# A change to a kernel

A Trainium2 kernel in raw Bass. Each change is traced through the code before it is run; then its result is given, and at the end why.

## The inputs

The reference program's inputs, by name, type and shape:

~~~text
x: float32 [32, 128, 128]
cond_1024: float32 [32, 128]
L0_cond_weight: float32 [128, 128]
L1_cond_conv_b: float32 [128]
L1_cond_Wp: float32 [128, 128]
L1_cond_bp: float32 [128]
L1_cond_Ws: float32 [128, 64]
L1_cond_bs: float32 [64]
L1_cond_A_log: float32 [64]
L1_cond_dt_log: float32 [64]
L1_cond_Wo: float32 [64, 128]
L1_cond_bo: float32 [128]
L2_cond_W: float32 [128, 256]
L2_cond_b: float32 [128]
L2_cond_alpha: float32 [128]
L3_cond_Wxz: float32 [128, 128]
L3_cond_bxz: float32 [128]
L3_cond_Whz: float32 [128, 128]
L3_cond_bhz: float32 [128]
L3_cond_Wxr: float32 [128, 128]
L3_cond_bxr: float32 [128]
L3_cond_Whr: float32 [128, 128]
L3_cond_bhr: float32 [128]
L3_cond_Wxh: float32 [128, 128]
L3_cond_bxh: float32 [128]
L3_cond_Whh: float32 [128, 128]
L3_cond_bhh: float32 [128]
L3_cond_Whq: float32 [128, 128]
L3_cond_bhq: float32 [128]
~~~

## The kernel

This version passes the check below. Parts that the changes do not touch are left out, as marked.

~~~python
import concourse.bass as bass
from concourse import mybir
from contextlib import ExitStack
BATCH = 32
TIME = 128
CH = 128
N_STATE = 64
COLS = TIME * BATCH
STEPS = 4
CHUNK = STEPS * BATCH
CHUNKS = TIME // STEPS
BANK = 512
SLABS = COLS // BANK
BLOCK = 32
WINDOWS = TIME // BLOCK
WCOLS = BLOCK * BATCH
GROUPS = CH // BLOCK
ROWLEN = 2 * BLOCK
HALF_B = BATCH // 2
HALF_T = TIME // 2
FIRST_WEIGHTS = 4
LEAD = 6
EPS = 1e-8
WEIGHTS = ["l0", "ws", "wp_b", "wp_c", "wo", "l2_h", "l2_z",
           "hr", "hz", "hh", "xr", "xz", "xh", "hq"]
VECTORS = ["conv_b", "bp_b", "bp_c", "bs", "bo", "a_log", "dt_log", "l2_b", "alpha",
           "bxr", "bhr", "bxz", "bhz", "bxh", "bhh"]
def build(nc, x, cond, weights, vectors, bhq, out):
    f32 = mybir.dt.float32
    ACT = mybir.ActivationFunctionType
    ALU = mybir.AluOpType
    ctx = ExitStack()
    with ctx:
        def sb(name, shape):
            return ctx.enter_context(nc.sbuf_tensor(name, shape, f32))
        def sem(name):
            return ctx.enter_context(nc.semaphore(name))
        x_nat = sb("x_nat", [128, CHUNKS, CH])
        xT = sb("xT", [CH, COLS])
        xs = sb("xs", [CH, COLS])
# ... lines 41 to 45 left out
        log_in = sb("log_in", [128, TIME * HALF_B + 2])
# ... lines 47 to 60 left out
        condT = sb("condT", [CH, BATCH])
# ... lines 62 to 65 left out
        dmod = sb("dmod", [CH, BATCH])
        filt = sb("filt", [CH, ROWLEN])
        filt_end = sb("filt_end", [1, ROWLEN])
        ident = sb("ident", [128, 128])
        flip = sb("flip", [BATCH, BATCH])
        ones = sb("ones", [128, BANK])
        proj_b = sb("proj_b", [128, 2])
        dt_a = sb("dt_a", [128, 2])
        leak = sb("leak", [CH, 1])
        gbias = sb("gbias", [CH, 3])
        dbias = sb("dbias", [CH, 4, CH])
        half = sb("half", [128, 1])
        warm = sb("warm", [128, 1])
        halved = sb("halved", [CH, 2, CH])
        r_sb = sb("r_sb", [CH, BATCH])
        z_sb = sb("z_sb", [CH, BATCH])
        q_sb = sb("q_sb", [CH, BATCH])
        zh_sb = sb("zh_sb", [CH, BATCH])
        omz_sb = sb("omz_sb", [CH, BATCH])
        cand_sb = sb("cand_sb", [CH, BATCH])
        new_sb = sb("new_sb", [CH, BATCH])
        hid = sb("hid", [CH, 2, STEPS, BATCH])
# ... lines 88 to 90 left out
        h2 = sb("h2", [CH, 2, STEPS, BATCH])
        x3 = sb("x3", [CH, 2, CHUNK])
        y_sb = sb("y_sb", [128, 2, CH])
        filt_dram = nc.dram_tensor("filt_dram", [(CH + 1) * ROWLEN], f32, kind="Internal")
        ps = ctx.enter_context(nc.psum_tensor("ps", [128, 8, BANK], f32))
# ... lines 96 to 100 left out
        SMALL = 7
        PROJ_B = 2
        BANK_U = [4, 5, 6, 7]
        BANK_B = [4, 5, 0, 1]
        BANK_C = [6, 7, 2, 3]
        BANK_Y = [(4, 5), (0, 1), (1, 3), (5, 7)]
        def w(name):
            return w_sb[:, WEIGHTS.index(name), :]
        def vec(name):
            k = VECTORS.index(name)
            return v_sb[:, k:k + 1]
        dt = soft[:, TIME * HALF_B + 1:TIME * HALF_B + 2]
        SOFT_AD = slice(TIME * HALF_B, TIME * HALF_B + 2)
        ZERO_DVE = 12
        XS_DVE = 4
        ADD_POOL = 2
        def wait_x1(engine, j):
            if j == 0:
                engine.wait_ge(x1_pool_done, ADD_POOL)
            else:
                engine.wait_ge(x1_done, 2 * (j + 1) - ADD_POOL)
        def win(j):
            return slice(j * BANK, (j + 1) * BANK)
        def bcast(t, n):
            return t[:, :].rearrange("p (o b) -> p o b", o=1).to_broadcast([CH, n, BATCH])
        def tb(t, lo, n):
            return t[:, lo:lo + n].rearrange("p (t b) -> p t b", b=BATCH)
# ... lines 128 to 135 left out
        ys_done, sq_done = sem("ys_done"), sem("sq_done")
        norm_mm, norm_in, norm_root, norm_step = (
            sem(n) for n in ("norm_mm", "norm_in", "norm_root", "norm_step"))
        x_turned, xT_done, xs_done, xs_pool_done, l0_mm, l0_scaled, x1_done, x1_pool_done = (
            sem(n) for n in ("x_turned", "xT_done", "xs_done", "xs_pool_done", "l0_mm", "l0_scaled", "x1_done",
                             "x1_pool_done"))
        win_done, conv_mm, conv_done = sem("win_done"), sem("conv_mm"), sem("conv_done")
        pb_mm, pb_done = sem("pb_mm"), sem("pb_done")
        relu_done, abs_done, tanh_done, log_done, soft_done = (
            sem(n) for n in ("relu_done", "abs_done", "tanh_done", "log_done", "soft_done"))
        decay_step, ad_relu, ad_abs, ad_tanh, ad_log = (
            sem(n) for n in ("decay_step", "ad_relu", "ad_abs", "ad_tanh", "ad_log"))
        u_mm, b_mm, c_mm, u_done = sem("u_mm"), sem("b_mm"), sem("c_mm"), sem("u_done")
        c_done = sem("c_done")
        carry_done = sem("carry_done")
        drive_done, scan_done, gated_done, y_mm, x2_done = (
            sem(n) for n in ("drive_done", "scan_done", "gated_done", "y_mm", "x2_done"))
        vec_done = sem("vec_done")
        pre_g, pre_sig, pre_gx, pre_s, pre_h = (
            sem(n) for n in ("pre_g", "pre_sig", "pre_gx", "pre_s", "pre_h"))
        r_ready, z_ready, c_ready, g_ready = (
# ... lines 157 to 159 left out
        q_done, zh_done, omz_done, new_done, hid_done, gx_done, s_done = (
            sem(n) for n in ("q_done", "zh_done", "omz_done", "new_done", "hid_done", "gx_done",
                             "s_done"))
# ... lines 163 to 167 left out
        def _(sp_eng):
            sp_eng.dma_start(cond_nat[:, :], cond).then_inc(ld_cond, 16)
            x_v = x.rearrange("b (c s) d -> s b c d", s=STEPS)
            hc = CHUNKS // 2
            def load_x(half):
                for s in range(STEPS):
                    sp_eng.dma_start(x_nat[s * BATCH:(s + 1) * BATCH, half * hc:(half + 1) * hc, :],
                                     x_v[s, :, half * hc:(half + 1) * hc, :]).then_inc(ld_x[half], 16)
            load_x(0)
            sp_eng.wait_ge(filt_done, 2)
            sp_eng.dma_start(filt_dram[0:CH * ROWLEN].rearrange("(d m) -> d m", m=ROWLEN),
                             filt[:, :]).then_inc(st_filt, 16)
            sp_eng.dma_start(filt_dram[CH * ROWLEN:(CH + 1) * ROWLEN].rearrange("(o m) -> o m", o=1),
                             filt_end[:, :]).then_inc(st_filt, 16)
            load_x(1)
            sp_eng.dma_start(w_sb[:, 1:FIRST_WEIGHTS, :],
                             weights[:, 1:FIRST_WEIGHTS, :]).then_inc(ld_w, 16)
            sp_eng.wait_ge(st_filt, 32)
            sp_eng.wait_ge(toep_zero_dve, 1)
            sp_eng.wait_ge(toep_zero_pool, 1)
            for g in range(GROUPS):
                src = bass.AP(filt_dram, g * BLOCK * ROWLEN,
                              [[1, BLOCK], [ROWLEN, BLOCK], [BLOCK, 2], [1, BLOCK]])
                rows = slice(g * BLOCK, (g + 1) * BLOCK)
                sp_eng.dma_start(toep[rows, :, :, rows], src).then_inc(ld_toep, 16)
            sp_eng.dma_start(w_sb[:, FIRST_WEIGHTS:, :],
                             weights[:, FIRST_WEIGHTS:, :]).then_inc(ld_w_rest, 16)
            sp_eng.dma_start(bhq_rows[:, :], bhq.rearrange("(o n) -> o n", o=1)
                             .to_broadcast([128, CH])).then_inc(ld_bhq, 16)
            def send(pair, par, c):
                sp_eng.wait_ge(y_done, c + 1)
                sp_eng.dma_start(out_v[bass.ds(c, 1), :, :, :].rearrange("o s b d -> (o s) b d"),
                                 y_sb[:, par, :]).then_inc(out_sent[par], 16)
            with sp_eng.Fori(0, CHUNKS // 2) as pair:
                send(pair, 0, pair * 2)
                send(pair, 1, pair * 2 + 1)
            for par in range(2):
                sp_eng.wait_ge(out_sent[par], 16 * (CHUNKS // 2 + par))
        @block.gpsimd
        def _(pool):
            nc.gpsimd.memset(ident[:, :], 0.0).then_inc(const_ready, 1)
            nc.gpsimd.memset(flip[:, :], 0.0).then_inc(const_ready, 1)
            pool.wait_ge(const_ready, 2)
            nc.gpsimd.affine_select(out=ident[:, :], in_=ident[:, :], compare_op=ALU.not_equal,
                                    fill=1.0, base=0, pattern=[[-1, 128]],
                                    channel_multiplier=1).then_inc(const_ready, 1)
            nc.gpsimd.affine_select(out=flip[:, :], in_=flip[:, :], compare_op=ALU.not_equal,
                                    fill=1.0, base=1 - BATCH, pattern=[[1, BATCH]],
                                    channel_multiplier=1).then_inc(const_ready, 1)
            nc.gpsimd.memset(ones[:, :], 1.0).then_inc(const_ready, 1)
            nc.gpsimd.memset(filt[:, :], 0.0).then_inc(const_ready, 1)
            nc.gpsimd.memset(filt_end[:, :], 0.0).then_inc(const_ready, 1)
            nc.gpsimd.memset(half[:, :], 0.5).then_inc(const_ready, 1)
            nc.gpsimd.memset(decay_t[:, :, :], 1.0).then_inc(const_ready, 1)
            pool.wait_ge(const_ready, 9)
            nc.gpsimd.memset(decay_t[:, :, 0:1], 0.0).then_inc(const_ready, 1)
            nc.gpsimd.memset(toep[:, ZERO_DVE:, :, :], 0.0).then_inc(toep_zero_pool, 1)
            for q in range(ADD_POOL):
                cols = slice(q * BANK, (q + 1) * BANK)
                pool.wait_ge(l0_scaled, q + 1)
                nc.gpsimd.tensor_tensor(x1[:, cols], x1[:, cols], xT[:, cols],
                                        ALU.add).then_inc(x1_pool_done, 1)
            pool.wait_ge(ys_done, 2)
            for q in range(XS_DVE, SLABS):
                pool.wait_ge(xT_done, q + 1)
                nc.gpsimd.tensor_tensor(tb(xs, q * BANK, BANK), tb(xT, q * BANK, BANK),
                                        bcast(ysT, BANK // BATCH), ALU.mult).then_inc(xs_pool_done, 1)
        @block.scalar
        def _(act):
            act.dma_start(w_sb[:, 0, :], weights[:, 0, :]).then_inc(ld_w0, 16)
            act.dma_start(v_sb[:, :], vectors).then_inc(ld_v, 16)
            act.wait_ge(norm_in, 1)
            nc.scalar.activation(norm[:, 1, :], norm[:, 0, :], ACT.Sqrt).then_inc(norm_root, 1)
            k_log = VECTORS.index("a_log")
            log_pair = v_sb[:, k_log:k_log + 2]
            def decay_parts():
                nc.scalar.activation(soft[:, SOFT_AD], log_pair, ACT.Relu).then_inc(ad_relu, 1)
                nc.scalar.activation(log_in[:, SOFT_AD], log_pair, ACT.Abs).then_inc(ad_abs, 1)
                act.wait_ge(ad_abs, 1)
                nc.scalar.activation(log_in[:, SOFT_AD], log_in[:, SOFT_AD], ACT.Tanh,
                                     scale=0.5).then_inc(ad_tanh, 1)
                act.wait_ge(ad_tanh, 1)
                nc.scalar.activation(log_in[:, SOFT_AD], log_in[:, SOFT_AD], ACT.Ln,
                                     scale=0.5, bias=half[:, 0:1]).then_inc(ad_log, 1)
                nc.scalar.activation(warm[:, :], half[:, :], ACT.Tanh)
            def copy_u(j):
                act.wait_ge(u_mm, j + 1)
                nc.scalar.activation(u_sb[:, win(j)], ps[:, BANK_U[j], :], ACT.Identity,
                                     bias=vec("bs")).then_inc(u_done, 1)
            act.wait_ge(const_ready, 8)
            act.wait_ge(ld_v, 16)
            for q in range(SLABS):
                act.wait_ge(x_turned, q + 1)
                nc.scalar.activation(xT[:, q * BANK:(q + 1) * BANK], ps[:, q % 2, :],
                                     ACT.Copy).then_inc(xT_done, 1)
                if q == SLABS // 2 + 2:
                    copy_u(0)
            for j in range(1, WINDOWS):
                copy_u(j)
            decay_parts()
            def absolute(j):
                act.wait_ge(b_mm, j + 1)
                nc.scalar.activation(log_in[:, win(j)], ps[:, BANK_B[j], :], ACT.Abs,
                                     bias=proj_b[:, 0:1]).then_inc(abs_done, 1)
            def tanh_b(j):
                act.wait_ge(abs_done, j + 1)
                nc.scalar.activation(log_in[:, win(j)], log_in[:, win(j)], ACT.Tanh,
                                     scale=0.5).then_inc(tanh_done, 1)
            def log_b(j):
                act.wait_ge(tanh_done, j + 1)
                nc.scalar.activation(log_in[:, win(j)], log_in[:, win(j)], ACT.Ln,
                                     scale=0.5, bias=half[:, 0:1]).then_inc(log_done, 1)
            def tanh_c(j):
                act.wait_ge(c_mm, j + 1)
                nc.scalar.activation(gate_c[:, j * BLOCK:(j + 1) * BLOCK, :], ps[:, BANK_C[j], :]
                                     .rearrange("p (t b) -> p t b", b=HALF_B), ACT.Tanh,
                                     bias=proj_b[:, 1:2]).then_inc(c_done, 1)
            def lead_step(t):
                act.wait_ge(pre_g, t + 1)
                nc.scalar.activation(g_sb[:, :], ps_g[:, (t % STEPS) * BATCH:(t % STEPS + 1) * BATCH],
                                     ACT.Tanh, scale=0.5).then_inc(pre_sig, 1)
                act.wait_ge(pre_s, t + 1)
                nc.scalar.activation(h2[:, t // STEPS % 2, t % STEPS, :], s_sb[:, :],
                                     ACT.Tanh, scale=0.5).then_inc(pre_h, 1)
            act.wait_ge(pb_done, 2)
            for h in range(2):
                for j in (2 * h, 2 * h + 1):
                    absolute(j)
                    tanh_b(j)
                if h == 1:
                    tanh_c(2)
                    tanh_c(3)
                log_b(2 * h)
                log_b(2 * h + 1)
                if h == 0:
                    tanh_c(0)
                    tanh_c(1)
            for t in range(LEAD):
                lead_step(t)
            def step(n, k8, l2):
                par, k = k8 // STEPS, k8 % STEPS
                here = slice(k * BATCH, (k + 1) * BATCH)
                par2, k2 = (k8 + LEAD) // STEPS % 2, (k8 + LEAD) % STEPS
                act.wait_ge(r_ready, n)
                nc.scalar.activation(r_sb[:, :], ps_r[par][:, here], ACT.Tanh,
                                     scale=0.5).then_inc(r_sig, 1)
                act.wait_ge(z_ready, n)
                nc.scalar.activation(z_sb[:, :], ps_z[par][:, here], ACT.Tanh,
                                     scale=0.5).then_inc(z_sig, 1)
                if l2:
                    act.wait_ge(g_ready, n)
                    nc.scalar.activation(g_sb[:, :], ps_g[:, k2 * BATCH:(k2 + 1) * BATCH],
                                         ACT.Tanh, scale=0.5).then_inc(g_sig, 1)
                act.wait_ge(c_ready, n)
                nc.scalar.activation(cand_sb[:, :], ps_c[par][:, here], ACT.Tanh).then_inc(c_tanh, 1)
                if l2:
                    act.wait_ge(s_done, n)
                    nc.scalar.activation(h2[:, par2, k2, :], s_sb[:, :], ACT.Tanh,
                                         scale=0.5).then_inc(h2_done, 1)
            pairs = CHUNKS // 2
            with act.Fori(0, pairs - 1) as pair:
                for k8 in range(2 * STEPS):
                    step(pair * (2 * STEPS) + (k8 + 1), k8, True)
            for k8 in range(2 * STEPS):
                step((pairs - 1) * 2 * STEPS + k8 + 1, k8, k8 < 2 * STEPS - LEAD)
        @block.vector
        def _(dve):
            nc.vector.memset(toep[:, 0:ZERO_DVE, :, :], 0.0).then_inc(toep_zero_dve, 1)
            dve.wait_ge(cond_turned, 2)
            dve.wait_ge(const_ready, 7)
            nc.vector.tensor_copy(filt[:, BLOCK - 1:2 * BLOCK - 1],
                                  ps[:, SMALL, BATCH:2 * BATCH]).then_inc(filt_done, 2)
            nc.vector.tensor_copy(condT[:, :], ps[:, SMALL, 0:BATCH]).then_inc(ys_done, 1)
            nc.vector.tensor_scalar(ysT[:, :], ps[:, SMALL, 0:BATCH], float(CH) ** -0.5, None,
                                    ALU.mult).then_inc(ys_done, 1)
            dve.wait_ge(ys_done, 2)
            nc.vector.tensor_tensor(ys_sq[:, :], ysT[:, :], ysT[:, :], ALU.mult).then_inc(sq_done, 1)
            dve.wait_ge(ld_w0, 16)
            nc.vector.tensor_tensor(w0_sq[:, :], w("l0"), w("l0"), ALU.mult).then_inc(sq_done, 1)
            dve.wait_ge(norm_mm, 1)
            nc.vector.tensor_scalar(norm[:, 0, :], ps[:, SMALL, 2 * BATCH:3 * BATCH], EPS, None,
# ... lines 349 to 375 left out
            def window(j):
                wait_x1(dve, j)
                nc.vector.transpose(
                    x1_win[:, :, j, :].rearrange("p d b -> p b d"),
                    tb(x1, j * WCOLS, WCOLS)[:, ::-1, :].rearrange("p t b -> p b t")
                ).then_inc(win_done, 1)
            def scale_x(q):
                dve.wait_ge(xT_done, q + 1)
                nc.vector.tensor_tensor(tb(xs, q * BANK, BANK), tb(xT, q * BANK, BANK),
                                        bcast(ysT, slab_t), ALU.mult).then_inc(xs_done, 1)
# ... lines 386 to 396 left out
            dve.wait_ge(ld_v, 16)
            dve.wait_ge(pb_mm, 2)
            nc.vector.tensor_tensor(proj_b[:, 0:1], ps[:, PROJ_B, 0:1], vec("bp_b"),
                                    ALU.add).then_inc(pb_done, 1)
            nc.vector.tensor_tensor(proj_b[:, 1:2], ps[:, PROJ_B, 1:2], vec("bp_c"),
                                    ALU.add).then_inc(pb_done, 1)
            dve.wait_ge(const_ready, 10)
            nc.vector.tensor_scalar(leak[:, :], vec("alpha"), -2.0, 2.0, ALU.mult,
                                    ALU.add).then_inc(vec_done, 1)
            for k, gate in enumerate(("r", "z", "h")):
                nc.vector.tensor_tensor(gbias[:, k:k + 1], vec("bx" + gate), vec("bh" + gate),
                                        ALU.add).then_inc(vec_done, 1)
            dve.wait_ge(vec_done, 4)
            for k in range(3):
                nc.vector.tensor_scalar(dbias[:, k, :], ident[:, :], gbias[:, k:k + 1], None,
                                        ALU.mult).then_inc(vec_done, 1)
            nc.vector.tensor_scalar(dbias[:, 3, :], ident[:, :], vec("l2_b"), None,
                                    ALU.mult).then_inc(vec_done, 1)
            def turn_back(j):
                dve.wait_ge(conv_mm, 1)
                src = ps[:, :, :].rearrange("p a (m j b) -> p j b (a m)", j=WINDOWS, b=BATCH)
                nc.vector.transpose(tb(conv, j * WCOLS, WCOLS).rearrange("p t b -> p b t"),
                                    src[:, j, :, :]).then_inc(conv_done, 1)
            def relu_b(j):
                dve.wait_ge(abs_done, j + 1)
                nc.vector.tensor_scalar(soft[:, win(j)], ps[:, BANK_B[j], :], proj_b[:, 0:1], 0.0,
                                        ALU.add, ALU.max).then_inc(relu_done, 1)
            def half_cols(j):
                return slice(j % 2 * BLOCK, (j % 2 + 1) * BLOCK)
            def soft_window(j):
                dve.wait_ge(log_done, j + 1)
                dve.wait_ge(relu_done, j + 1)
                nc.vector.tensor_tensor(soft[:, win(j)], soft[:, win(j)], log_in[:, win(j)],
                                        ALU.subtract).then_inc(soft_done, 1)
            def drive_window(j):
                dve.wait_ge(soft_done, j + 2)
                dve.wait_ge(u_done, j + 1)
                nc.vector.tensor_tensor(
                    drive[:, j // 2, :, half_cols(j)].rearrange("p b t -> p t b"),
                    u_sb[:, win(j)].rearrange("p (t b) -> p t b", b=HALF_B),
                    soft[:, win(j)].rearrange("p (t b) -> p t b", b=HALF_B),
                    ALU.mult).then_inc(drive_done, 1)
            def scan(h):
                dve.wait_ge(drive_done, 2 * (h + 1))
                if h == 1:
                    nc.vector.scalar_tensor_tensor(
                        out=drive[:, 1, :, 0:1], in0=state[:, 0, :, HALF_T - 1:HALF_T],
                        scalar=dt_a[:, 1:2], in1=drive[:, 1, :, 0:1],
                        op0=ALU.mult, op1=ALU.add).then_inc(carry_done, 1)
                    dve.wait_ge(carry_done, 1)
                nc.vector.tensor_tensor_scan(state[:, h, :, :].rearrange("p b t -> p (b t)"),
                                             decay_t[:, :, :].rearrange("p b t -> p (b t)"),
                                             drive[:, h, :, :].rearrange("p b t -> p (b t)"),
                                             0.0, ALU.mult, ALU.add).then_inc(scan_done, 1)
            def gate_window(j):
                dve.wait_ge(c_done, j + 1)
                dve.wait_ge(scan_done, j // 2 + 1)
                nc.vector.scalar_tensor_tensor(
                    out=gated[:, j * BLOCK:(j + 1) * BLOCK, :],
                    in0=state[:, j // 2, :, half_cols(j)].rearrange("p b t -> p t b"),
                    scalar=dt, in1=gate_c[:, j * BLOCK:(j + 1) * BLOCK, :],
                    op0=ALU.mult, op1=ALU.mult).then_inc(gated_done, 1)
            def x2_window(j):
                dve.wait_ge(y_mm, j + 1)
                for hb in range(2):
                    cols = slice(hb * HALF_B, (hb + 1) * HALF_B)
                    nc.vector.scalar_tensor_tensor(
                        out=tb(x2, j * WCOLS, WCOLS)[:, :, cols],
                        in0=ps[:, BANK_Y[j][hb], :].rearrange("p (t b) -> p t b", b=HALF_B),
                        scalar=vec("bo"), in1=tb(x1, j * WCOLS, WCOLS)[:, :, cols],
                        op0=ALU.add, op1=ALU.add).then_inc(x2_done, 1)
            def lead_step(t):
                dve.wait_ge(pre_sig, t + 1)
                nc.vector.scalar_tensor_tensor(
                    out=gx_sb[:, :], in0=g_sb[:, :], scalar=1.0, in1=x2[:, t * BATCH:(t + 1) * BATCH],
                    op0=ALU.add, op1=ALU.mult).then_inc(pre_gx, 1)
                dve.wait_ge(pre_gx, t + 1)
                nc.vector.scalar_tensor_tensor(
                    out=s_sb[:, :], in0=h2[:, (t - 1) // STEPS % 2, (t - 1) % STEPS, :],
                    scalar=leak[:, :], in1=gx_sb[:, :], op0=ALU.mult, op1=ALU.add
                ).then_inc(pre_s, 1)
                if t % STEPS == STEPS - 1:
                    c = t // STEPS
                    dve.wait_ge(pre_h, t + 2)
                    nc.vector.tensor_tensor(x3[:, c % 2, :], x2[:, c * CHUNK:(c + 1) * CHUNK],
                                            h2[:, c % 2, :, :].rearrange("p s b -> p (s b)"),
                                            ALU.add).then_inc(x3_done, 1)
            dve.wait_ge(ld_w_rest, 16)
            for k, name in enumerate(("hr", "hh")):
                nc.vector.tensor_scalar(halved[:, k, :], w(name), 0.5, None,
                                        ALU.mult).then_inc(vec_done, 1)
            dve.wait_ge(ad_log, 1)
            nc.vector.tensor_tensor(soft[:, SOFT_AD], soft[:, SOFT_AD], log_in[:, SOFT_AD],
                                    ALU.subtract).then_inc(soft_done, 1)
            dve.wait_ge(soft_done, 1)
            nc.vector.tensor_tensor(dt_a[:, 0:1], soft[:, SOFT_AD.start:SOFT_AD.start + 1], dt,
                                    ALU.mult).then_inc(decay_step, 1)
            dve.wait_ge(decay_step, 1)
            nc.vector.tensor_scalar(dt_a[:, 1:2], dt_a[:, 0:1], -1.0, 1.0, ALU.mult,
                                    ALU.add).then_inc(decay_step, 1)
            dve.wait_ge(decay_step, 2)
            nc.vector.tensor_scalar(decay_t[:, :, :], decay_t[:, :, :], dt_a[:, 1:2], None,
                                    ALU.mult).then_inc(decay_step, 1)
            dve.wait_ge(pb_done, 2)
            dve.wait_ge(decay_step, 3)
            for j in range(WINDOWS):
                turn_back(j)
            relu_b(0)
            relu_b(1)
            soft_window(0)
            drive_window(0)
            soft_window(1)
            drive_window(1)
            scan(0)
            gate_window(0)
            gate_window(1)
            dve.wait_ge(ys_done, 2)
            nc.vector.tensor_copy(h2[:, 1, STEPS - 1, :], condT[:, :]).then_inc(pre_h, 1)
            nc.vector.tensor_copy(hid[:, 1, STEPS - 1, :], condT[:, :]).then_inc(hid_done, 1)
            relu_b(2)
            relu_b(3)
            x2_window(0)
            soft_window(2)
            x2_window(1)
            dve.wait_ge(pre_h, 1)
            dve.wait_ge(x2_done, 2)
            lead_step(0)
            drive_window(2)
            lead_step(1)
            soft_window(3)
            drive_window(3)
            lead_step(2)
            scan(1)
            lead_step(3)
            gate_window(2)
            gate_window(3)
            lead_step(4)
            x2_window(2)
            lead_step(5)
            x2_window(3)
            dve.wait_ge(x2_done, 2 * WINDOWS)
            dve.wait_ge(ld_bhq, 16)
            nc.vector.memset(y_sb[:, 1, :], 0.0).then_inc(out_sent[1], 16)
            def send_y(c, par, sent):
                if not isinstance(sent, int) or sent > 0:
                    dve.wait_ge(out_sent[par], sent)
                dve.wait_ge(y_ready, c + 1)
                nc.vector.tensor_tensor(y_sb[:, par, :], ps_y, bhq_rows[:, :],
                                        ALU.add).then_inc(y_done, 1)
            def step(n, t_off, k8, l2, out_chunk, out_count):
                par, k = k8 // STEPS, k8 % STEPS
                prev = hid[:, (k8 - 1) // STEPS % 2, (k8 - 1) % STEPS, :]
                t2 = k8 + LEAD
                par2, k2 = t2 // STEPS % 2, t2 % STEPS
                prev2 = h2[:, (t2 - 1) // STEPS % 2, (t2 - 1) % STEPS, :]
                dve.wait_ge(r_sig, n)
                dve.wait_ge(hid_done, n)
                nc.vector.scalar_tensor_tensor(out=q_sb[:, :], in0=r_sb[:, :], scalar=1.0, in1=prev,
                                               op0=ALU.add, op1=ALU.mult).then_inc(q_done, 1)
                dve.wait_ge(z_sig, n)
                nc.vector.scalar_tensor_tensor(out=zh_sb[:, :], in0=z_sb[:, :], scalar=1.0, in1=prev,
                                               op0=ALU.add, op1=ALU.mult).then_inc(zh_done, 1)
                nc.vector.tensor_scalar(omz_sb[:, :], z_sb[:, :], -0.5, 0.5, ALU.mult,
                                        ALU.add).then_inc(omz_done, 1)
                if l2:
                    dve.wait_ge(g_sig, n)
                    col = t_off + (k8 + LEAD) * BATCH
                    nc.vector.scalar_tensor_tensor(
                        out=gx_sb[:, :], in0=g_sb[:, :], scalar=1.0, in1=x2[:, bass.ds(col, BATCH)],
                        op0=ALU.add, op1=ALU.mult).then_inc(gx_done, 1)
                dve.wait_ge(c_tanh, n)
                dve.wait_ge(omz_done, n)
                nc.vector.tensor_tensor(new_sb[:, :], omz_sb[:, :], cand_sb[:, :],
                                        ALU.mult).then_inc(new_done, 1)
                if l2:
                    dve.wait_ge(gx_done, n)
                    nc.vector.scalar_tensor_tensor(out=s_sb[:, :], in0=prev2, scalar=leak[:, :],
                                                   in1=gx_sb[:, :], op0=ALU.mult,
                                                   op1=ALU.add).then_inc(s_done, 1)
                dve.wait_ge(new_done, n)
                nc.vector.scalar_tensor_tensor(out=hid[:, par, k, :], in0=zh_sb[:, :], scalar=0.5,
                                               in1=new_sb[:, :], op0=ALU.mult,
                                               op1=ALU.add).then_inc(hid_done, 1)
                if k == 1 and out_count is not None:
                    send_y(out_chunk, 1 - par, out_count)
                if l2 and k2 == STEPS - 1:
                    dve.wait_ge(h2_done, n)
                    lo = t_off + (k8 + LEAD - (STEPS - 1)) * BATCH
                    nc.vector.tensor_tensor(x3[:, par2, :], x2[:, bass.ds(lo, CHUNK)],
                                            h2[:, par2, :, :].rearrange("p s b -> p (s b)"),
                                            ALU.add).then_inc(x3_done, 1)
            pairs = CHUNKS // 2
            def chunk_pair(pair, peeled, last):
                for k8 in range(2 * STEPS):
                    par = k8 // STEPS
                    out_chunk = pair * 2 + (par - 1)
                    out_count = None if peeled and par == 0 else pair * 16
                    step(pair * (2 * STEPS) + (k8 + 1), pair * (2 * CHUNK), k8,
                         not last or k8 < 2 * STEPS - LEAD, out_chunk, out_count)
# ... lines 596 to 601 left out
        def _(pe):
            def mm(o, lhsT, rhs, start=True, stop=True):
                return nc.tensor.matmul(o, lhsT, rhs, start=start, stop=stop, skip_group_check=True)
            def keep_streaming(o, times=1):
                for _ in range(times):
                    mm(o, ident[:, :], ones[:, 0:o.shape[-1]])
            FREE = 4
# ... lines 609 to 632 left out
            def l0(q):
                if q < XS_DVE:
                    pe.wait_ge(xs_done, q + 1)
                else:
                    pe.wait_ge(xs_pool_done, q + 1 - XS_DVE)
                if q >= 2:
                    pe.wait_ge(l0_scaled, q - 1)
                mm(ps[:, 2 + q % 2, :], w("l0"), xs[:, q * BANK:(q + 1) * BANK]).then_inc(l0_mm, 1)
            def conv_channel(i):
                bank, at = i // per, i % per * CHUNK
                rhs = x1_win[:, i, :, :].rearrange("p j b -> p (j b)")
                mm(ps[:, bank, at:at + CHUNK], toep[:, i, 0, :], rhs, stop=False)
                return mm(ps[:, bank, at + BATCH:at + CHUNK], toep[:, i, 1, :],
                          rhs[:, 0:(WINDOWS - 1) * BATCH], start=False)
            def batch_halves(name, src, j, bank, done):
                for hb in range(2):
                    rhs = tb(src, j * WCOLS, WCOLS)[:, :, hb * HALF_B:(hb + 1) * HALF_B]
                    last = mm(ps[hb * N_STATE:(hb + 1) * N_STATE, bank, :],
                              w(name)[:, 0:N_STATE], rhs)
                last.then_inc(done, 1)
            def project_b(j):
                if j == 0:
                    pe.wait_ge(conv_done, WINDOWS)
                batch_halves("wp_b", conv, j, BANK_B[j], b_mm)
            def project_c(j):
                batch_halves("wp_c", conv, j, BANK_C[j], c_mm)
            def project_y(j):
                pe.wait_ge(gated_done, j + 1)
                if j < 2:
                    pe.wait_ge(relu_done, 2 * (j + 1))
                elif j == 2:
                    pe.wait_ge(c_done, WINDOWS)
                    pe.wait_ge(x2_done, 4)
                for swap in range(2):
                    project_y_half(j, swap)
            def project_y_half(j, swap):
                for hb in range(2):
                    rows = slice(hb * N_STATE, (hb + 1) * N_STATE)
                    outs = slice((hb ^ swap) * N_STATE, ((hb ^ swap) + 1) * N_STATE)
                    last = mm(ps[outs, BANK_Y[j][hb], :], w("wo")[rows, outs],
                              gated[rows, j * BLOCK:(j + 1) * BLOCK, :]
                              .rearrange("p t b -> p (t b)"))
                if swap:
                    last.then_inc(y_mm, 1)
# ... lines 677 to 692 left out
            pe.wait_ge(ld_v, 16)
            pe.wait_ge(l0_scaled, SLABS)
            for k, name in enumerate(("wp_b", "wp_c")):
                mm(ps[:, PROJ_B, k:k + 1], w(name), vec("conv_b")).then_inc(pb_mm, 1)
            keep_streaming(ps[:, 0, :], 2)
            pe.wait_ge(win_done, WINDOWS)
            pe.wait_ge(ld_toep, 16 * GROUPS)
            pe.wait_ge(u_done, WINDOWS)
            pe.wait_ge(pb_done, 2)
            for i in range(BLOCK):
                last = conv_channel(i)
            last.then_inc(conv_mm, 1)
            for j in range(WINDOWS):
                project_b(j)
            for j in range(WINDOWS):
                project_c(j)
            pe.wait_ge(ld_w_rest, 16)
            pe.wait_ge(relu_done, 1)
            keep_streaming(ps[:, BANK_B[0], :], 2)
            project_y(0)
            project_y(1)
            DIAG = {"r": 0, "z": 1, "h": 2, "g": 3}
            def bias(o, gate):
                return mm(o, dbias[:, DIAG[gate], :], ones[:, 0:CHUNK], stop=False)
            def project(o, name, rhs):
                return mm(o, w(name), rhs, start=False)
            def project_twice(o, name, rhs):
                return mm(o, halved[:, ("hr", "hh").index(name), :], rhs, start=False)
            def at_step(o, k):
                return o[:, k * BATCH:(k + 1) * BATCH]
            pe.wait_ge(vec_done, 10)
            pe.wait_ge(c_done, 2)
            pe.wait_ge(x2_done, 2)
            def lead_step(t):
                if t % STEPS == 0:
                    if t:
                        pe.wait_ge(pre_sig, t)
                    bias(ps_g, "g")
                    project(ps_g, "l2_z", x2[:, t * BATCH:t * BATCH + CHUNK])
                pe.wait_ge(pre_h, t + 1)
                project(at_step(ps_g, t % STEPS), "l2_h",
                        h2[:, (t - 1) // STEPS % 2, (t - 1) % STEPS, :]).then_inc(pre_g, 1)
            spare = ps[:, 7, :]
            lead_step(0)
            keep_streaming(spare, 1)
            lead_step(1)
            keep_streaming(spare, 1)
            lead_step(2)
            keep_streaming(spare, 1)
            lead_step(3)
            keep_streaming(spare, 1)
            lead_step(4)
            project_y(2)
            pe.wait_ge(x3_done, 1)
            pe.wait_ge(x2_done, 4)
            for gate, o in (("r", ps_r), ("z", ps_z), ("h", ps_c)):
                bias(o[0], gate)
                project(o[0], "x" + gate, x3[:, 0, :])
            lead_step(5)
            pe.wait_ge(hid_done, 1)
            h_init = hid[:, 1, STEPS - 1, :]
            project(at_step(ps_r[0], 0), "hr", h_init).then_inc(r_ready, 1)
            project(at_step(ps_z[0], 0), "hz", h_init).then_inc(z_ready, 1)
            project_y(3)
            pe.wait_ge(pre_h, LEAD + 1)
            project(at_step(ps_g, LEAD % STEPS), "l2_h",
                    h2[:, (LEAD - 1) // STEPS % 2, (LEAD - 1) % STEPS, :]).then_inc(g_ready, 1)
            pe.wait_ge(x2_done, 6)
            keep_streaming(ps[:, 1, :], 2)
            pe.wait_ge(x2_done, 2 * WINDOWS)
            def fill(slot, pair, par, first, last_chunk, no_l2):
                nxt = 1 - par
                if slot == 1 and not first:
                    mm(ps_y, x3[:, nxt, :], ident[:, :], start=False).then_inc(y_ready, 1)
                elif slot > 9 or last_chunk or slot == 1 or (slot in (4, 5) and no_l2):
                    if slot > 9 and not last_chunk:
                        if not first:
                            pe.wait_ge(y_done, pair * 2 + par)
                        keep_streaming(ps_y)
                    else:
                        keep_streaming(ps_c[nxt])
                if last_chunk:
                    return
                if slot == 2:
                    bias(ps_r[nxt], "r")
                if slot == 3:
                    bias(ps_z[nxt], "z")
                if slot == 4 and not no_l2:
                    pe.wait_ge(g_sig, pair * (2 * STEPS) + (par * STEPS + 2))
                    bias(ps_g, "g")
                if slot == 5 and not no_l2:
                    lo = pair * (2 * CHUNK) + (par + 2) * CHUNK
                    project(ps_g, "l2_z", x2[:, bass.ds(lo, CHUNK)])
                if slot == 6:
                    bias(ps_c[nxt], "h")
                if slot == 7:
                    pe.wait_ge(x3_done, pair * 2 + (par + 2))
                    project(ps_r[nxt], "xr", x3[:, nxt, :])
                if slot == 8:
                    project(ps_z[nxt], "xz", x3[:, nxt, :])
                if slot == 9:
                    project(ps_c[nxt], "xh", x3[:, nxt, :])
            def step(pair, k8, peeled, last):
                par, k = k8 // STEPS, k8 % STEPS
                n = pair * (2 * STEPS) + (k8 + 1)
                first = peeled and par == 0
                last_chunk = last and par == 1
                no_l2 = last
                nxt8 = (k8 + 1) % (2 * STEPS)
                npar, nk = nxt8 // STEPS, nxt8 % STEPS
                if last and k8 == 2 * STEPS - 1:
                    pe.wait_ge(q_done, n)
                    project_twice(at_step(ps_c[par], k), "hh", q_sb[:, :]).then_inc(c_ready, 1)
                    return
                pe.wait_ge(q_done, n)
                project_twice(at_step(ps_c[par], k), "hh", q_sb[:, :]).then_inc(c_ready, 1)
                for slot in {0: (1, 2), 1: (4, 5), 2: (7, 8), 3: (9, 10)}[k]:
                    fill(slot, pair, par, first, last_chunk, no_l2)
                pe.wait_ge(zh_done, n)
                project_twice(at_step(ps_r[npar], nk), "hr", zh_sb[:, :])
                pe.wait_ge(new_done, n)
                project(at_step(ps_r[npar], nk), "hr", new_sb[:, :]).then_inc(r_ready, 1)
                pe.wait_ge(hid_done, n + 1)
                project(at_step(ps_z[npar], nk), "hz", hid[:, par, k, :]).then_inc(z_ready, 1)
                t2 = k8 + 1 + LEAD
                if not last or k8 + 1 < 2 * STEPS - LEAD:
                    pe.wait_ge(h2_done, n)
                    project(at_step(ps_g, t2 % STEPS), "l2_h",
                            h2[:, (t2 - 1) // STEPS % 2, (t2 - 1) % STEPS, :]).then_inc(g_ready, 1)
                if k < STEPS - 1:
                    fill({0: 3, 1: 6, 2: 10}[k], pair, par, first, last_chunk, no_l2)
                else:
                    if not first:
                        pe.wait_ge(y_done, pair * 2 + par)
                    mm(ps_y, hid[:, par, :, :].rearrange("p s b -> p (s b)"), w("hq"), stop=False)
# ... lines 828 to 840 left out
def kernel(**inputs):
# ... lines 842 to 874 left out
    args = [nc.dram_tensor(k, a.shape, mybir.dt.from_np(a.dtype), kind="ExternalInput").ap()
            for k, a in arrays.items()]
    out = nc.dram_tensor("out", i["x"].shape, mybir.dt.float32, kind="ExternalOutput").ap()
# ... lines 878 to 881 left out
~~~

## The check

Each version is built for the chip and then run in the instruction-level simulator with its race detector on. The run must end, and the outputs must be finite and agree with the reference within bounds. A version can fail by a data race, a semaphore race, a deadlock, NaN or inf, wrong values, a read of memory that it has not written, or a refusal by the build. The simulator fills memory that was never written with NaN and refuses most reads of bytes that still belong to an earlier tile. The race detector takes semaphore waits and drains, with what follows from them, as order. Queue order serves between TensorE's matmuls and transposes, except in the row-tile case below; on another engine it does not order a compute instruction's write after an earlier compute instruction's read, whatever the distance. It also counts as data races, when nothing orders them, two engines on one PSUM bank and 32-partition quadrant, reads included; two matmuls from different row tiles of one tiling mode into one bank and quadrant; and two Pool instructions in which different Q7 cores both read or both write the same 16 partitions, the cores being counted from each operand's start partition. A wait on an engine's compute instruction covers its earlier compute instructions. Most reads of SBUF or PSUM bytes last written under another tensor's name are refused, padding included.

## Change 1, to the kernel above

~~~diff
--- before.py
+++ after.py
@@ -69,12 +69,13 @@
         ident = sb("ident", [128, 128])
         flip = sb("flip", [BATCH, BATCH])
         ones = sb("ones", [128, BANK])
-        proj_b = sb("proj_b", [128, 2])
+        proj_b = sb("proj_b", [128, 3])
         dt_a = sb("dt_a", [128, 2])
         leak = sb("leak", [CH, 1])
         gbias = sb("gbias", [CH, 3])
         dbias = sb("dbias", [CH, 4, CH])
         half = sb("half", [128, 1])
+        negated = sb("negated", [128, BANK])
         warm = sb("warm", [128, 1])
         halved = sb("halved", [CH, 2, CH])
         r_sb = sb("r_sb", [CH, BATCH])
@@ -139,15 +140,16 @@
         x_turned, xT_done, xs_done, xs_pool_done, l0_mm, l0_scaled, x1_done, x1_pool_done = (
             sem(n) for n in ("x_turned", "xT_done", "xs_done", "xs_pool_done", "l0_mm", "l0_scaled", "x1_done",
                              "x1_pool_done"))
-        win_done, conv_mm, conv_done = sem("win_done"), sem("conv_mm"), sem("conv_done")
+        win_done, conv_mm, conv_copied, conv_done = (
+            sem(n) for n in ("win_done", "conv_mm", "conv_copied", "conv_done"))
         pb_mm, pb_done = sem("pb_mm"), sem("pb_done")
-        relu_done, abs_done, tanh_done, log_done, soft_done = (
-            sem(n) for n in ("relu_done", "abs_done", "tanh_done", "log_done", "soft_done"))
+        relu_done, abs_pool_done, abs_dve_done, tanh_done, log_done, soft_done = (
+            sem(n) for n in ("relu_done", "abs_pool_done", "abs_dve_done", "tanh_done", "log_done", "soft_done"))
         decay_step, ad_relu, ad_abs, ad_tanh, ad_log = (
             sem(n) for n in ("decay_step", "ad_relu", "ad_abs", "ad_tanh", "ad_log"))
         u_mm, b_mm, c_mm, u_done = sem("u_mm"), sem("b_mm"), sem("c_mm"), sem("u_done")
         c_done = sem("c_done")
-        carry_done = sem("carry_done")
+        carry_done, neg_done = sem("carry_done"), sem("neg_done")
         drive_done, scan_done, gated_done, y_mm, x2_done = (
             sem(n) for n in ("drive_done", "scan_done", "gated_done", "y_mm", "x2_done"))
         vec_done = sem("vec_done")
@@ -232,6 +234,13 @@
                 pool.wait_ge(xT_done, q + 1)
                 nc.gpsimd.tensor_tensor(tb(xs, q * BANK, BANK), tb(xT, q * BANK, BANK),
                                         bcast(ysT, BANK // BATCH), ALU.mult).then_inc(xs_pool_done, 1)
+            for j in (0, 2):
+                pool.wait_ge(tanh_done, j + 1)
+                nc.gpsimd.tensor_scalar(negated[:, :], log_in[:, win(j)], -1.0, None,
+                                        ALU.mult).then_inc(neg_done, 1)
+                pool.wait_ge(neg_done, j // 2 + 1)
+                nc.gpsimd.tensor_tensor(log_in[:, win(j)], log_in[:, win(j)], negated[:, :],
+                                        ALU.max).then_inc(abs_pool_done, 1)
         @block.scalar
         def _(act):
             act.dma_start(w_sb[:, 0, :], weights[:, 0, :]).then_inc(ld_w0, 16)
@@ -265,16 +274,12 @@
             for j in range(1, WINDOWS):
                 copy_u(j)
             decay_parts()
-            def absolute(j):
+            def tanh_b(j):
                 act.wait_ge(b_mm, j + 1)
-                nc.scalar.activation(log_in[:, win(j)], ps[:, BANK_B[j], :], ACT.Abs,
-                                     bias=proj_b[:, 0:1]).then_inc(abs_done, 1)
-            def tanh_b(j):
-                act.wait_ge(abs_done, j + 1)
-                nc.scalar.activation(log_in[:, win(j)], log_in[:, win(j)], ACT.Tanh,
-                                     scale=0.5).then_inc(tanh_done, 1)
+                nc.scalar.activation(log_in[:, win(j)], ps[:, BANK_B[j], :], ACT.Tanh,
+                                     bias=proj_b[:, 2:3], scale=0.5).then_inc(tanh_done, 1)
             def log_b(j):
-                act.wait_ge(tanh_done, j + 1)
+                act.wait_ge((abs_pool_done, abs_dve_done)[j % 2], j // 2 + 1)
                 nc.scalar.activation(log_in[:, win(j)], log_in[:, win(j)], ACT.Ln,
                                      scale=0.5, bias=half[:, 0:1]).then_inc(log_done, 1)
             def tanh_c(j):
@@ -289,25 +294,23 @@
                 act.wait_ge(pre_s, t + 1)
                 nc.scalar.activation(h2[:, t // STEPS % 2, t % STEPS, :], s_sb[:, :],
                                      ACT.Tanh, scale=0.5).then_inc(pre_h, 1)
-            act.wait_ge(pb_done, 2)
-            for h in range(2):
-                for j in (2 * h, 2 * h + 1):
-                    absolute(j)
-                    tanh_b(j)
-                if h == 1:
-                    tanh_c(2)
-                    tanh_c(3)
-                log_b(2 * h)
-                log_b(2 * h + 1)
-                if h == 0:
-                    tanh_c(0)
-                    tanh_c(1)
+            for bank in range(SLABS):
+                act.wait_ge(conv_mm, bank + 1)
+                nc.scalar.activation(xs[:, bank * BANK:(bank + 1) * BANK], ps[:, bank, :],
+                                     ACT.Copy).then_inc(conv_copied, 1)
+            act.wait_ge(pb_done, 3)
+            for j in range(WINDOWS):
+                tanh_b(j)
+            for j in range(WINDOWS):
+                log_b(j)
+            for j in range(WINDOWS):
+                tanh_c(j)
             for t in range(LEAD):
                 lead_step(t)
-            def step(n, k8, l2):
+            def gates(n, k8, l2):
                 par, k = k8 // STEPS, k8 % STEPS
                 here = slice(k * BATCH, (k + 1) * BATCH)
-                par2, k2 = (k8 + LEAD) // STEPS % 2, (k8 + LEAD) % STEPS
+                k2 = (k8 + LEAD) % STEPS
                 act.wait_ge(r_ready, n)
                 nc.scalar.activation(r_sb[:, :], ps_r[par][:, here], ACT.Tanh,
                                      scale=0.5).then_inc(r_sig, 1)
@@ -318,6 +321,10 @@
                     act.wait_ge(g_ready, n)
                     nc.scalar.activation(g_sb[:, :], ps_g[:, k2 * BATCH:(k2 + 1) * BATCH],
                                          ACT.Tanh, scale=0.5).then_inc(g_sig, 1)
+            def candidate(n, k8, l2):
+                par, k = k8 // STEPS, k8 % STEPS
+                here = slice(k * BATCH, (k + 1) * BATCH)
+                par2, k2 = (k8 + LEAD) // STEPS % 2, (k8 + LEAD) % STEPS
                 act.wait_ge(c_ready, n)
                 nc.scalar.activation(cand_sb[:, :], ps_c[par][:, here], ACT.Tanh).then_inc(c_tanh, 1)
                 if l2:
@@ -325,11 +332,16 @@
                     nc.scalar.activation(h2[:, par2, k2, :], s_sb[:, :], ACT.Tanh,
                                          scale=0.5).then_inc(h2_done, 1)
             pairs = CHUNKS // 2
+            steps = 2 * STEPS
+            gates(1, 0, True)
             with act.Fori(0, pairs - 1) as pair:
-                for k8 in range(2 * STEPS):
-                    step(pair * (2 * STEPS) + (k8 + 1), k8, True)
-            for k8 in range(2 * STEPS):
-                step((pairs - 1) * 2 * STEPS + k8 + 1, k8, k8 < 2 * STEPS - LEAD)
+                for k8 in range(steps):
+                    candidate(pair * steps + (k8 + 1), k8, True)
+                    gates(pair * steps + (k8 + 2), (k8 + 1) % steps, True)
+            for k8 in range(steps):
+                candidate((pairs - 1) * steps + k8 + 1, k8, k8 < steps - LEAD)
+                if k8 + 1 < steps:
+                    gates((pairs - 1) * steps + k8 + 2, k8 + 1, k8 + 1 < steps - LEAD)
         @block.vector
         def _(dve):
             nc.vector.memset(toep[:, 0:ZERO_DVE, :, :], 0.0).then_inc(toep_zero_dve, 1)
@@ -400,6 +412,9 @@
                                     ALU.add).then_inc(pb_done, 1)
             nc.vector.tensor_tensor(proj_b[:, 1:2], ps[:, PROJ_B, 1:2], vec("bp_c"),
                                     ALU.add).then_inc(pb_done, 1)
+            dve.wait_ge(pb_done, 2)
+            nc.vector.tensor_scalar(proj_b[:, 2:3], proj_b[:, 0:1], 0.5, None,
+                                    ALU.mult).then_inc(pb_done, 1)
             dve.wait_ge(const_ready, 10)
             nc.vector.tensor_scalar(leak[:, :], vec("alpha"), -2.0, 2.0, ALU.mult,
                                     ALU.add).then_inc(vec_done, 1)
@@ -413,12 +428,17 @@
             nc.vector.tensor_scalar(dbias[:, 3, :], ident[:, :], vec("l2_b"), None,
                                     ALU.mult).then_inc(vec_done, 1)
             def turn_back(j):
-                dve.wait_ge(conv_mm, 1)
-                src = ps[:, :, :].rearrange("p a (m j b) -> p j b (a m)", j=WINDOWS, b=BATCH)
+                dve.wait_ge(conv_copied, SLABS)
+                src = xs[:, :].rearrange("p (m j b) -> p j b m", j=WINDOWS, b=BATCH)
                 nc.vector.transpose(tb(conv, j * WCOLS, WCOLS).rearrange("p t b -> p b t"),
                                     src[:, j, :, :]).then_inc(conv_done, 1)
+            def abs_b(j):
+                dve.wait_ge(tanh_done, j + 1)
+                nc.vector.scalar_tensor_tensor(
+                    out=log_in[:, win(j)], in0=log_in[:, win(j)], scalar=-1.0,
+                    in1=log_in[:, win(j)], op0=ALU.mult, op1=ALU.max).then_inc(abs_dve_done, 1)
             def relu_b(j):
-                dve.wait_ge(abs_done, j + 1)
+                dve.wait_ge(tanh_done, j + 1)
                 nc.vector.tensor_scalar(soft[:, win(j)], ps[:, BANK_B[j], :], proj_b[:, 0:1], 0.0,
                                         ALU.add, ALU.max).then_inc(relu_done, 1)
             def half_cols(j):
@@ -497,12 +517,17 @@
             dve.wait_ge(decay_step, 2)
             nc.vector.tensor_scalar(decay_t[:, :, :], decay_t[:, :, :], dt_a[:, 1:2], None,
                                     ALU.mult).then_inc(decay_step, 1)
-            dve.wait_ge(pb_done, 2)
+            dve.wait_ge(pb_done, 3)
             dve.wait_ge(decay_step, 3)
             for j in range(WINDOWS):
                 turn_back(j)
+            abs_b(1)
             relu_b(0)
             relu_b(1)
+            abs_b(3)
+            dve.wait_ge(ys_done, 2)
+            nc.vector.tensor_copy(h2[:, 1, STEPS - 1, :], condT[:, :]).then_inc(pre_h, 1)
+            nc.vector.tensor_copy(hid[:, 1, STEPS - 1, :], condT[:, :]).then_inc(hid_done, 1)
             soft_window(0)
             drive_window(0)
             soft_window(1)
@@ -510,30 +535,27 @@
             scan(0)
             gate_window(0)
             gate_window(1)
-            dve.wait_ge(ys_done, 2)
-            nc.vector.tensor_copy(h2[:, 1, STEPS - 1, :], condT[:, :]).then_inc(pre_h, 1)
-            nc.vector.tensor_copy(hid[:, 1, STEPS - 1, :], condT[:, :]).then_inc(hid_done, 1)
             relu_b(2)
             relu_b(3)
+            soft_window(2)
             x2_window(0)
-            soft_window(2)
-            x2_window(1)
+            drive_window(2)
+            soft_window(3)
+            drive_window(3)
             dve.wait_ge(pre_h, 1)
             dve.wait_ge(x2_done, 2)
             lead_step(0)
-            drive_window(2)
+            x2_window(1)
             lead_step(1)
-            soft_window(3)
-            drive_window(3)
+            scan(1)
             lead_step(2)
-            scan(1)
-            lead_step(3)
             gate_window(2)
             gate_window(3)
+            lead_step(3)
+            x2_window(2)
             lead_step(4)
-            x2_window(2)
+            x2_window(3)
             lead_step(5)
-            x2_window(3)
             dve.wait_ge(x2_done, 2 * WINDOWS)
             dve.wait_ge(ld_bhq, 16)
             nc.vector.memset(y_sb[:, 1, :], 0.0).then_inc(out_sent[1], 16)
@@ -651,8 +673,7 @@
                               w(name)[:, 0:N_STATE], rhs)
                 last.then_inc(done, 1)
             def project_b(j):
-                if j == 0:
-                    pe.wait_ge(conv_done, WINDOWS)
+                pe.wait_ge(conv_done, j + 1)
                 batch_halves("wp_b", conv, j, BANK_B[j], b_mm)
             def project_c(j):
                 batch_halves("wp_c", conv, j, BANK_C[j], c_mm)
@@ -701,14 +722,17 @@
             pe.wait_ge(pb_done, 2)
             for i in range(BLOCK):
                 last = conv_channel(i)
-            last.then_inc(conv_mm, 1)
+                if i % per == per - 1:
+                    last.then_inc(conv_mm, 1)
+            pe.wait_ge(conv_copied, 1)
+            keep_streaming(ps[:, 0, :], 2)
             for j in range(WINDOWS):
                 project_b(j)
             for j in range(WINDOWS):
                 project_c(j)
             pe.wait_ge(ld_w_rest, 16)
             pe.wait_ge(relu_done, 1)
-            keep_streaming(ps[:, BANK_B[0], :], 2)
+            keep_streaming(ps[:, BANK_B[0], :], 5)
             project_y(0)
             project_y(1)
             DIAG = {"r": 0, "z": 1, "h": 2, "g": 3}
@@ -740,9 +764,10 @@
             lead_step(2)
             keep_streaming(spare, 1)
             lead_step(3)
+            project_y(2)
             keep_streaming(spare, 1)
             lead_step(4)
-            project_y(2)
+            project_y(3)
             pe.wait_ge(x3_done, 1)
             pe.wait_ge(x2_done, 4)
             for gate, o in (("r", ps_r), ("z", ps_z), ("h", ps_c)):
@@ -753,13 +778,11 @@
             h_init = hid[:, 1, STEPS - 1, :]
             project(at_step(ps_r[0], 0), "hr", h_init).then_inc(r_ready, 1)
             project(at_step(ps_z[0], 0), "hz", h_init).then_inc(z_ready, 1)
-            project_y(3)
             pe.wait_ge(pre_h, LEAD + 1)
             project(at_step(ps_g, LEAD % STEPS), "l2_h",
                     h2[:, (LEAD - 1) // STEPS % 2, (LEAD - 1) % STEPS, :]).then_inc(g_ready, 1)
-            pe.wait_ge(x2_done, 6)
-            keep_streaming(ps[:, 1, :], 2)
             pe.wait_ge(x2_done, 2 * WINDOWS)
+            keep_streaming(ps[:, 1, :], 1)
             def fill(slot, pair, par, first, last_chunk, no_l2):
                 nxt = 1 - par
                 if slot == 1 and not first:
~~~

### Trace

1. Hunks in order.
 - `proj_b` grows to [128, 3]. New SBUF `negated` [128, 512] f32, 2 KiB per partition.
 - Semaphores: `conv_copied`, `abs_pool_done`, `abs_dve_done` and `neg_done` are new; `abs_done` goes.
 - Pool: a loop over j = 0, 2 computes |log_in| through `negated`.
 - ACT: `absolute` goes, `tanh_b` reads PSUM with bias `proj_b[:, 2:3]`, `log_b` waits on the split abs semaphores. Eight bank copies go into `xs`, the wait becomes pb_done 3, and the order is all tanh, all log, all tanh_c.
 - ACT recurrence: `step` splits into `gates` and `candidate`.
 - DVE: third `proj_b` column; `turn_back` reads `xs`; `abs_b` is new; `relu_b` waits on tanh_done. The h2/hid seeds, x2, drive and scan calls move.
 - PE: per-window conv_done waits, conv_mm per bank, streaming into bank 0 after conv_copied 1, five streams into bank 4. project_y(2) and (3) move earlier, and the last streaming moves after x2_done 8.

2. Bias column. DVE increments pb_done to 2, waits for 2, writes column 2 as 0.5*column 0, and increments to 3. ACT waits `pb_done, 3` before `tanh_b`. tanh(0.5*p + 0.5*b) equals the old half-scaled argument; its sign is removed later, and |tanh(v/2)| = tanh(|v|/2). The algebra holds. PE's wait for pb_done 2 still covers both reads of bank 2 before conv overwrites it.

3. Conv copies. With 32 channels of 128 columns, per is 4, so the increments fall at i = 3, 7, ..., 31 and conv_mm reaches 8. ACT waits for bank+1 before copying a bank, while PE writes only later banks. Could `xs` still be in use? PE waited `l0_scaled, SLABS` before conv, so every l0 matmul reading `xs` is finished, and those matmuls waited for its DVE and Pool writers. `turn_back` waits `conv_copied, SLABS`. Its view (m j b) has 32*4*32 = 4096 columns, and m follows channel order as the old (a m) view did. These accesses are ordered.

4. Streaming after conv writes bank 0 after `conv_copied, 1`, when ACT has moved on to banks 1 to 7. project_b(0) waits conv_done 1, which follows all eight copies, so banks 4, 5, 0 and 1 are free. No bank is shared here.

5. ACT and DVE on PSUM. tanh_b reads banks 4, 5, 0, 1. relu_b(j) waits tanh_done j+1, so ACT has left that bank; ACT's later tanh_c calls use 6, 7, 2, 3. PE's five streams into bank 4 wait relu_done 1. project_y(0) waits relu_done 2 and project_y(1) waits relu_done 4 before taking banks 0 and 1.

6. Pool loop, first trip j = 0. `pool.wait_ge(tanh_done, 1)`. The tensor_scalar writes `negated` and neg_done becomes 1. `pool.wait_ge(neg_done, 1)` orders the read of `negated` behind that write. Then tensor_tensor reads log_in window 0 and `negated`, writes window 0, and increments abs_pool_done to 1 when it completes. The operands are all SBUF, so both instructions are legal for Pool.

7. Second trip j = 2. `pool.wait_ge(tanh_done, 3)`, then the tensor_scalar writes the same `negated[:, :]`. Is that write ordered after the first tensor_tensor's read? Pool waits on abs_pool_done nowhere. The earlier neg_done wait covers only the tensor_scalar before the read.

8. Could tanh_done 3 carry the order indirectly? ACT's tanh_b(2) waits `b_mm, 3` and follows tanh_b(0) and tanh_b(1). The first ACT wait on abs_pool_done is in `log_b(0)`, after tanh_b(3). PE's project_b(2) waits conv_done 3; DVE's turn_back calls wait for conv_copied and precede its abs and soft work. No link leads back to the Pool tensor_tensor. Nothing orders write 2 after read 1, and Pool queue order does not order a write after an earlier read. The Trainium skill's GPSIMD engine reference says completion gates only what waits on the instruction's semaphore and does not hold back the next Pool instruction. This pair is present on every schedule.

9. The log_in windows: Pool rewrites window 0 after tanh_done 1, and log_b(0) waits abs_pool_done 1. Window 2 is read by log_b(2) after abs_pool_done 2. DVE abs_b(1) and abs_b(3) serve windows 1 and 3 with abs_dve_done 1 and 2. These close.

10. Deadlock? ACT's log_b(3) needs abs_b(3), which DVE issues before any soft_window. DVE gate_window(0) needs c_done 1, issued after the logs, which need only the abs steps. relu_b(2) and relu_b(3) precede x2_window(0), and PE's project_y(1) needs relu_done 4. DVE gate_window(2) precedes lead_step(3), so PE's project_y(2) after lead_step(3) has gated_done 3. Its x2_done 4 comes from x2_window(1), after DVE lead_step(0). x2_window(2) then finds y_mm 3, and x2_window(3), after DVE lead_step(4), finds y_mm 4 from PE's project_y(3). No cycle appears.

11. Recurrence. gates(1) runs first, then the 15 loop trips alternate candidate n and gates n+1 up to gates(121). The tail runs candidates 121 to 128 with gates 122 to 128. This is the old instruction sequence, and l2 ends at k8 = 1 as before. The seed copies moved earlier still wait `ys_done, 2`, and pre_h 1 still precedes ACT's first pre_h increment.

12. Weighing. Lines for some PSUM names are left out, and so are lines of finish_x1, kernel and turn_x. The 2 KiB of growth gives no visible space fault. The one fault is the reuse of `negated` by Pool at j = 2 without a wait on abs_pool_done 1. The numbers would probably be right, since each core walks its own partitions in turn, but the race detector should report a write after an unordered read. A data race is forecast.

Verdict before the run: it fails with a data race (chance of passing: 5 in 100).

### Result

The version was refused by the build.

~~~text
AssertionError: tensor_tensor on nc.gpsimd: max with in0 dt.float32, in1 dt.float32 and out dt.float32 has no Pool-engine datapath: with a floating-point out the Pool engine runs only pow, or add, subtract and mult on floating-point inputs (neuron-cc: NCC_IBIR766 "the Pool engine only supports pow/add/subtract/mult for float TensorTensor", or NCC_IXCG966 / NCC_IXCG083 when in0 is a 32- or 64-bit integer); use nc.vector.tensor_tensor
  line 901, in kernel: build(nc, *args, out)
  line 208, in build: @block.gpsimd
  line 242, in _: nc.gpsimd.tensor_tensor(log_in[:, win(j)], log_in[:, win(j)], negated[:, :],
~~~

## Trying a fix

The message refuses the Pool `nc.gpsimd.tensor_tensor` with `ALU.max` at line 242: with float inputs and output, that engine runs only pow, add, subtract and mult there. Change 1 brought the line in; step 6 passed it as legal because its operands are in SBUF. A repair can form the absolute value with an allowed two-tensor op. For t the tanh, |t| = 2*max(t, 0) - t, exact in fp32, so `tensor_scalar` can take the max against 0.0 and the factor 2.0, and `tensor_tensor` can subtract. This keeps windows 0 and 2 on Pool, as the change meant; moving them to `abs_b` would not. The refusal also hides the fault of steps 7 and 8: at j = 2 `negated` is rewritten with no wait on `abs_pool_done` 1, so that wait is added.

~~~diff
--- before.py
+++ after.py
@@ -237,9 +237,11 @@
             for j in (0, 2):
                 pool.wait_ge(tanh_done, j + 1)
-                nc.gpsimd.tensor_scalar(negated[:, :], log_in[:, win(j)], -1.0, None,
-                                        ALU.mult).then_inc(neg_done, 1)
+                if j > 0:
+                    pool.wait_ge(abs_pool_done, j // 2)
+                nc.gpsimd.tensor_scalar(negated[:, :], log_in[:, win(j)], 0.0, 2.0,
+                                        ALU.max, ALU.mult).then_inc(neg_done, 1)
                 pool.wait_ge(neg_done, j // 2 + 1)
-                nc.gpsimd.tensor_tensor(log_in[:, win(j)], log_in[:, win(j)], negated[:, :],
-                                        ALU.max).then_inc(abs_pool_done, 1)
+                nc.gpsimd.tensor_tensor(log_in[:, win(j)], negated[:, :], log_in[:, win(j)],
+                                        ALU.subtract).then_inc(abs_pool_done, 1)
         @block.scalar
         def _(act):
~~~

Subtract is on the message's list, and 2*max(t, 0) - t gives t for positive and -t for negative values. The wait for `abs_pool_done` 1 puts the second write of `negated` after the first read, and that count comes from Pool's own earlier instruction, so it cannot deadlock. The main risk is that max in a Pool `tensor_scalar` is refused too; the message speaks only of `tensor_tensor`. A hidden fault among the moved PSUM accesses is a smaller risk. A pass is likelier. Chance of passing: 76 in 100.

The patched version passed the check.

The patched version passed; it was not run on a chip. The patch cures the fault: Pool still forms the absolute values of windows 0 and 2, and no part of the change is given up. The run shows that max is accepted in a Pool `tensor_scalar`. Both edits ran together, so the need for the added wait on `abs_pool_done` is not proven by a run; it rests on the check's rule.

## Why change 1 failed

What decides is the pairing of operation, dtype and engine, a rule that comes from the build's message and covers `tensor_tensor`. It is applied while `@block.gpsimd` is traced, before any wait or count matters. The preceding `tensor_scalar` with `ALU.mult` drew no objection. Before the change the absolute value was `ACT.Abs` on ScalarE, so no such pairing arose.

A second rule, the check's, did not decide this result: on Pool, queue order does not put a write after an earlier read.

On a chip. The build refuses this version, so no program exists and nothing reaches a chip.

The trace in hindsight. The forecast was right that the version fails and wrong about how: it named a data race, and the build refused the version. Step 6 failed: it says "The operands are all SBUF, so both instructions are legal for Pool." It checked the memory space and assumed the rest, never testing `ALU.max` against float32 on `nc.gpsimd`. The printed code gave a warning: Pool's other `tensor_tensor` calls use only `ALU.add` and `ALU.mult`, and every `sb` tensor is `f32`. That contrast prompts the check; the list of supported operations itself comes from the message.

Steps 7 and 8 named a second fault, the rewrite of `negated` at j = 2 with no wait on `abs_pool_done`. By the check's stated rule a race report is likely, but no run showed it: the failing version never reached the simulator, and the patched version has the wait. What step 8 takes from the GPSIMD page is true, but the stale reads that the page reports concern partitions that a different core wrote, while in this pair each core stays on its own partitions. Step 12 called this reuse "the one fault", which is false: the refused `ALU.max` is another, and a build refusal precedes any simulation.

To carry over. When elementwise work moves to `nc.gpsimd.tensor_tensor`, check the operation together with the input and output dtypes, not only that the operands lie in SBUF: by this message, with a floating-point output the builder accepts there only pow, or add, subtract and mult on floating-point inputs, so it refuses a float32 `ALU.max`.
